# Splitting the first activation load into two transfers with their own semaphores, with the statistics waits and the PE warm-up length adjusted to match

A Trainium2 kernel in raw Bass, reviewed for correctness before it was run.

## The reference

~~~python
import numpy as np
import jax
import jax.numpy as jnp
def _softmax(x, axis=-1):
    return jax.nn.softmax(x, axis=axis)
def _gelu(x):
    return jax.nn.gelu(x, approximate=True)
def _silu(x):
    return jax.nn.silu(x)
def _sigmoid(x):
    return jax.nn.sigmoid(x)
def _layernorm(x, axis=-1, eps=1e-05):
    m = jnp.mean(x, axis=axis, keepdims=True)
    v = jnp.var(x, axis=axis, keepdims=True)
    return (x - m) / jnp.sqrt(v + eps)
def _scatter_add(tgt, idx, src, axis=0):
    return tgt.at[idx].add(src)
def _segment_sum(src, seg, n):
    return jax.ops.segment_sum(src, seg, n)
kernel_name = 'mk_macaron_d1_jaxref_r8_368061'
def setup_inputs(seed: int=0):
    np.random.seed(seed)
    _w = jnp.asarray
    def _L0_attn_setup():
        import jax, jax.numpy as jnp
        import numpy as np
        B, T, D = (8, 512, 128)
        def log_g(x):
            return jnp.where(x >= 0, jnp.log(jnp.maximum(x, 0) + 0.5), -jax.nn.softplus(-x))
        key = jax.random.key(seed)
        kx, kf, ki, kh = jax.random.split(key, 4)
        s = 1.0 / np.sqrt(D).astype(np.float32)
        return {'x': jax.random.normal(kx, (B, T, D), dtype=jnp.float32), 'Wf': jax.random.normal(kf, (D, D), dtype=jnp.float32) * s, 'Wi': jax.random.normal(ki, (D, D), dtype=jnp.float32) * s, 'Wh': jax.random.normal(kh, (D, D), dtype=jnp.float32) * s}
    _L0_attn_in = _L0_attn_setup()
    def _L0_ffn_setup():
        import jax, jax.numpy as jnp
        import numpy as np
        EPS = 1e-08
        def _ternary_linear(x, w):
            alpha = jnp.mean(jnp.abs(w))
            w_t = jnp.sign(w) * (jnp.abs(w) > 0.5 * alpha).astype(w.dtype)
            w_q = w + jax.lax.stop_gradient(w_t - w)
            d = x.shape[-1]
            rms = jnp.sqrt(jnp.sum(x * x, axis=-1, keepdims=True)) / jnp.sqrt(jnp.asarray(d, x.dtype))
            x_norm = x / (rms + EPS)
            return jnp.einsum('bsd,fd->bsf', x_norm, w_q)
        key = jax.random.key(seed)
        k1, k2, k3 = jax.random.split(key, 3)
        d_model, d_ff = (128, 512)
        B, S = (4, 512)
        x = jax.random.normal(k1, (B, S, d_model), dtype=jnp.float32)
        w_up = jax.random.normal(k2, (d_ff, d_model), dtype=jnp.float32) * 0.02
        w_down = jax.random.normal(k3, (d_model, d_ff), dtype=jnp.float32) * 0.02
        return {'x': x, 'w_up': w_up, 'w_down': w_down}
    _L0_ffn_in = _L0_ffn_setup()
    _d = {'L0_attn_x': _L0_attn_in['x'], 'L0_attn_Wf': _L0_attn_in['Wf'], 'L0_attn_Wi': _L0_attn_in['Wi'], 'L0_attn_Wh': _L0_attn_in['Wh'], 'L0_ffn_w_up': _L0_ffn_in['w_up'], 'L0_ffn_w_down': _L0_ffn_in['w_down']}
    _x0 = _d['L0_attn_x']
    _d['L0_attn_x'] = jax.random.normal(jax.random.fold_in(jax.random.key(seed), 1), (32, 256, 128), dtype=_x0.dtype)
    del _x0
    return _d
def reference(L0_attn_x, L0_attn_Wf, L0_attn_Wi, L0_attn_Wh, L0_ffn_w_up, L0_ffn_w_down):
    def _L0_attn_ref(x, Wf, Wi, Wh):
        import jax, jax.numpy as jnp
        import numpy as np
        B, T, D = (8, 512, 128)
        def log_g(x):
            return jnp.where(x >= 0, jnp.log(jnp.maximum(x, 0) + 0.5), -jax.nn.softplus(-x))
        log_f = jax.nn.log_sigmoid(jnp.einsum('btd,ed->bte', x, Wf))
        log_i = jax.nn.log_sigmoid(jnp.einsum('btd,ed->bte', x, Wi))
        log_tilde_h = log_g(jnp.einsum('btd,ed->bte', x, Wh))
        b, t, d = x.shape
        log_h0 = jnp.full((b, 1, d), jnp.log(jnp.float32(0.5)), dtype=x.dtype)
        log_values = jnp.concatenate([log_h0, log_i + log_tilde_h], axis=1)
        a_star = jnp.concatenate([jnp.zeros((b, 1, d), x.dtype), jnp.cumsum(log_f, axis=1)], axis=1)
        log_h0_plus_b_star = jax.lax.associative_scan(jnp.logaddexp, log_values - a_star, axis=1)
        log_h = a_star + log_h0_plus_b_star
        return jnp.exp(log_h)[:, 1:]
    def _L0_ffn_ref(x, w_up, w_down):
        import jax, jax.numpy as jnp
        import numpy as np
        EPS = 1e-08
        def _ternary_linear(x, w):
            alpha = jnp.mean(jnp.abs(w))
            w_t = jnp.sign(w) * (jnp.abs(w) > 0.5 * alpha).astype(w.dtype)
            w_q = w + jax.lax.stop_gradient(w_t - w)
            d = x.shape[-1]
            rms = jnp.sqrt(jnp.sum(x * x, axis=-1, keepdims=True)) / jnp.sqrt(jnp.asarray(d, x.dtype))
            x_norm = x / (rms + EPS)
            return jnp.einsum('bsd,fd->bsf', x_norm, w_q)
        h = jax.nn.gelu(_ternary_linear(x, w_up), approximate=False)
        return _ternary_linear(h, w_down)
    x = L0_attn_x
    x = x + 0.5 * _L0_ffn_ref(_layernorm(x, axis=-1), L0_ffn_w_up, L0_ffn_w_down)
    x = x + _L0_attn_ref(_layernorm(x, axis=-1), L0_attn_Wf, L0_attn_Wi, L0_attn_Wh)
    x = x + 0.5 * _L0_ffn_ref(_layernorm(x, axis=-1), L0_ffn_w_up, L0_ffn_w_down)
    return x
_drawn_inputs = setup_inputs
def setup_inputs(seed=0):
    import zlib
    import numpy as np
    out = dict(_drawn_inputs(seed))
    spreads = {}
    factors = {}
    for name, (base, spread) in spreads.items():
        noise = np.random.default_rng([zlib.crc32(name.encode()), seed]).standard_normal(out[name].shape)
        drawn = base * np.exp(spread * noise) if base else spread * noise
        out[name] = jnp.asarray(drawn.astype(out[name].dtype))
    for name, factor in factors.items():
        out[name] = (out[name] * factor).astype(out[name].dtype)
    return out
~~~

## The kernel before

This version passed the check below.

Parts that the change does not touch are left out, as marked.

~~~python
from contextlib import ExitStack
import concourse.bass as bass
from concourse import mybir
F32 = mybir.dt.float32
F16 = mybir.dt.float16
BF16 = mybir.dt.bfloat16
ALU = mybir.AluOpType
ACT = mybir.ActivationFunctionType
AXIS = mybir.AxisListType
P = 128
TILES = 4
GT = TILES * P
LN_EPS = 1e-5
RMS_EPS = 1e-8
H_SPLIT = 0.5
XN_SPLIT = 4096.0
POOL_TILES = 2
BY_ACT = 4
HALF = P // 2
OFF_DIAGONAL = -float(2 ** 60)
def build_macaron(nc, x_in, w_f, w_i, w_h, w_up, w_down, x_out):
    batch, seq, d = x_in.shape
# ... lines 23 to 25 left out
    groups = tiles // TILES
    assert d == P and chunks == 4 and GT % seq == 0 and groups % 2 == 0
    x_src = x_in.rearrange("b s d -> (b s) d").rearrange("(n p) d -> p n d", p=P)
    x_dst = x_out.rearrange("b s d -> (b s) d").rearrange("(n p) d -> p n d", p=P)
    with ExitStack() as ctx:
        def sb(name, shape, dt=F32):
            return ctx.enter_context(nc.sbuf_tensor(name, shape, dt))
        def sem(name):
            return ctx.enter_context(nc.semaphore(name))
        X = sb("X", [P, tiles, d])
        ident = sb("ident", [P, P])
        ident16 = sb("ident16", [P, P], BF16)
        off_diag = sb("off_diag", [P, TILES, HALF], BF16)
        ones = sb("ones", [P, P])
        half = sb("half", [P, TILES, 3])
        minus_half = sb("minus_half", [P, TILES])
        up_raw = sb("up_raw", [P, chunks, d])
        down_raw = sb("down_raw", [P, dff])
        gate_raw = sb("gate_raw", [P, 3, d])
        magnitude = sb("magnitude", [P, 2, dff])
        signs = sb("signs", [P, 2, dff])
        abs_sum = sb("abs_sum", [P, 2])
        limit = sb("limit", [P, 2])
        up_w = sb("up_w", [P, dff], F16)
        down_w = sb("down_w", [P, chunks, d], F16)
        down_w_half = sb("down_w_half", [P, chunks, d], F16)
        gate_w = sb("gate_w", [P, 3, d])
        st = sb("st", [P, 3, 2, TILES, 6])
        mv = [sb(f"mv{l}", [P, tiles, 4]) for l in range(3)]
        neg_mean = [sb(f"neg_mean{l}", [P, tiles]) for l in range(3)]
        shift = [None, sb("shift1", [P, tiles]), sb("shift2", [P, 2 * TILES])]
        rstd1 = sb("rstd1", [P, tiles])
        scale = [sb("scale0", [P, tiles, 2]), None, sb("scale2", [P, tiles, 2])]
        var_eps = sb("var_eps", [P, 2, TILES])
        root = [sb(f"root{l}", [P, 2, TILES, 4]) for l in range(3)]
        den = [sb(f"den{l}", [P, 2, TILES, 2]) for l in range(3)]
        xn = sb("xn", [P, 2, TILES, d])
        xt_hi = sb("xt_hi", [P, 2, GT], F16)
        xt_lo = sb("xt_lo", [P, 2, GT], F16)
        h_hi = sb("h_hi", [P, 2, chunks, GT], F16)
        h_lo = sb("h_lo", [P, 2, chunks, GT], F16)
        square_junk = sb("square_junk", [P, 2, TILES, P], BF16)
        ssq = sb("ssq", [P, 2, TILES])
        rms = sb("rms", [P, 2, TILES])
        rms_den = sb("rms_den", [P, 4, TILES])
        y_scale = sb("y_scale", [P, 4, TILES])
        xt = sb("xt", [P, 2, GT])
        sig_h = sb("sig_h", [P, 2, GT])
        sig_i = sb("sig_i", [P, 2, GT])
        cand = sb("cand", [P, 2, GT])
        inject = sb("inject", [P, 2, GT])
        hidden = sb("hidden", [P, 2, GT])
        T = ctx.enter_context(nc.psum_tensor("T", [P, GT], F32))
        G = ctx.enter_context(nc.psum_tensor("G", [P, TILES, P], F32))
        U01 = ctx.enter_context(nc.psum_tensor("U01", [P, 2, GT], F32))
        U23 = ctx.enter_context(nc.psum_tensor("U23", [P, 2, GT], F32))
        Y = ctx.enter_context(nc.psum_tensor("Y", [P, 2, TILES, d], F32))
        U = [U01, U23]
        Z = [[U01[:, 0, :], U01[:, 1, :], U23[:, 0, :]],
             [U23[:, 1, :], Y[:, 0].rearrange("p t d -> p (t d)"), Y[:, 1].rearrange("p t d -> p (t d)")]]
        O = G
        def z(g):
            if g == 1:
                return [Z[1][0], Z[0][0], Z[0][1]]
            return [Z[0][0], Z[1][1], Z[0][2]] if g == 2 else Z[g % 2]
        LAST = 2 * groups - 1
        scaled = cand[:, 0, :].rearrange("p (t d) -> p t d", d=d)
        def gram_of(F):
            return T[:].rearrange("p (t e) -> p t e", e=P) if F == LAST else G
        def down_tile(F, t):
            return U[t // 2][:, t % 2, 0:d] if F == LAST else Y[:, F % 2, t, :]
        total = [G[:, 0, 0:1], U23[:, 1, 0:1]]
        x_loaded = [sem(f"x_loaded{g}") for g in range(groups)]
        x_stored = sem("x_stored")
        w_up_loaded, w_down_loaded, w_gate_loaded = sem("w_up_loaded"), sem("w_down_loaded"), sem("w_gate_loaded")
        consts_set, ident_zero, floor_set = sem("consts_set"), sem("ident_zero"), sem("floor_set")
        wsum_done, wtotal_done, limit_done = sem("wsum_done"), sem("wtotal_done"), sem("limit_done")
        mask_done = sem("mask_done")
        signs_done, ternary_done = sem("signs_done"), sem("ternary_done")
        w_turned, gate_taken = sem("w_turned"), sem("gate_taken")
        var_first, den_first, xn_first = sem("var_first"), sem("den_first"), sem("xn_first")
        stats_done = [sem(f"stats_done{l}") for l in range(3)]
        mv_done = [sem(f"mv_done{l}") for l in range(3)]
        var_set = [sem(f"var_set{l}") for l in range(3)]
        root_done = [sem(f"root_done{l}") for l in range(3)]
        den_done = [sem(f"den_done{l}") for l in range(3)]
        rstd_done = [sem(f"rstd_done{l}") for l in range(3)]
        shift_done = [None, sem("shift_done1"), sem("shift_done2")]
        xn_act_ready = sem("xn_act_ready")
        xn_ready, xt_ready, xt_taken, hi_ready = sem("xn_ready"), sem("xt_ready"), sem("xt_taken"), sem("hi_ready")
        up_ready, gelu_done = sem("up_ready"), sem("gelu_done")
        h_hi_done, h_lo_done, w_halved = sem("h_hi_done"), sem("h_lo_done"), sem("w_halved")
        gram_done, ssq_done, rms_ready = sem("gram_done"), sem("ssq_done"), sem("rms_ready")
        rms_den_done, y_scale_done = sem("rms_den_done"), sem("y_scale_done")
        down_done, ffn_added, last_added = sem("down_done"), sem("ffn_added"), sem("last_added")
        scaled_done, pool_added, rows_added = sem("scaled_done"), sem("pool_added"), sem("rows_added")
        last_down = sem("last_down")
        gate_ready, sig_done, cand_done = sem("gate_ready"), sem("sig_done"), sem("cand_done")
        inject_done, scan_done = sem("inject_done"), sem("scan_done")
        turned_back, rnn_added = sem("turned_back"), sem("rnn_added")
        block = ctx.enter_context(nc.Block())
        def cols(g, n=TILES):
            return slice(g * TILES, g * TILES + n)
        def rides_with(F):
            l, k = (0, F) if F < groups else (2, F - groups)
            return (l, k + 5) if k + 5 < groups else None
        def rider(l, g):
            return None if g < 5 else g - 5 if l == 0 else g - 5 + groups
        alone = [F for F in range(2 * groups) if not rides_with(F)]
        def rstd(l, c):
            return rstd1[:, c:c + 1] if l == 1 else scale[l][:, c, 0:1]
        def y_factor(F, t):
            if not rides_with(F):
                return y_scale[:, F % 4, t:t + 1]
            l, g = rides_with(F)
            return scale[l][:, g * TILES + t, 1:2]
        def y_ready(engine, F):
            if rides_with(F):
                l, g = rides_with(F)
                engine.wait_ge(rstd_done[l], g + 1)
            else:
                engine.wait_ge(y_scale_done, alone.index(F) + 1)
        def by_both(n):
            return groups + 2 <= n <= 2 * groups
        def of_ffn(F):
            return F % groups
        def diagonal_by_max(F):
            return F >= 2 * groups - 4 or F == groups - 2
        def last_tile_late(F):
            return 1 <= F < groups - 2 or groups < F < 2 * groups - 5
        def up_within_down(F):
            return 2 * groups - 4 <= F < LAST
        @block.sync
        def _(sp):
            for g in range(groups):
                sp.dma_start(X[:, cols(g), :], x_src[:, cols(g), :]).then_inc(x_loaded[g], 16)
                if g == 1:
                    sp.dma_start(up_raw[:], w_up.rearrange("(c p) d -> p c d", p=P)).then_inc(w_up_loaded, 16)
                    sp.dma_start(down_raw[:], w_down).then_inc(w_down_loaded, 16)
                    for n, w in enumerate((w_h, w_i, w_f)):
                        sp.dma_start(gate_raw[:, n, :], w).then_inc(w_gate_loaded, 16)
            for g in range(groups - 2):
                sp.wait_ge(ffn_added, groups + g + 1)
                sp.dma_start(x_dst[:, cols(g), :], X[:, cols(g), :]).then_inc(x_stored, 16)
            sp.wait_ge(last_added, 1)
            sp.dma_start(x_dst[:, tiles - 4:tiles - 2, :], X[:, tiles - 4:tiles - 2, :]).then_inc(x_stored, 16)
            sp.wait_ge(pool_added, 1)
            sp.dma_start(x_dst[:, tiles - 8:tiles - 6, :], X[:, tiles - 8:tiles - 6, :]).then_inc(x_stored, 16)
            sp.wait_ge(rows_added, 1)
            sp.dma_start(x_dst[:, tiles - 6:tiles - 4, :], X[:, tiles - 6:tiles - 4, :]).then_inc(x_stored, 16)
            sp.wait_ge(x_stored, 16 * (groups + 2))
        @block.gpsimd
        def _(pool):
            eng = nc.gpsimd
            eng.memset(ident[:], 0.0).then_inc(ident_zero, 1)
            eng.memset(ones[:], 1.0).then_inc(consts_set, 1)
            eng.memset(half[:], 0.5).then_inc(consts_set, 1)
            eng.memset(minus_half[:], -0.5).then_inc(consts_set, 1)
            pool.wait_ge(ident_zero, 1)
            eng.affine_select(out=ident[:], in_=ident[:], compare_op=ALU.not_equal, fill=1.0, base=0,
                              pattern=[[-1, P]], channel_multiplier=1).then_inc(consts_set, 1)
            def gram_constants():
                eng.memset(ident16[:], 0.0).then_inc(ident_zero, 1)
                eng.memset(off_diag[:], OFF_DIAGONAL).then_inc(ident_zero, 1)
                pool.wait_ge(ident_zero, 3)
                eng.affine_select(out=ident16[:], in_=ident16[:], compare_op=ALU.not_equal, fill=1.0, base=0,
                                  pattern=[[-1, P]], channel_multiplier=1).then_inc(consts_set, 1)
                for n in range(2):
                    eng.affine_select(out=off_diag[:], in_=off_diag[:], compare_op=ALU.not_equal, fill=0.0, base=-n * HALF,
                                      pattern=[[0, TILES], [-1, HALF]], channel_multiplier=1).then_inc(mask_done, 1)
                    pool.wait_ge(mask_done, n + 1)
            def ln_moments(l, g):
                pool.wait_ge(mv_done[l], g + 1)
                eng.tensor_scalar(mv[l][:, cols(g), 2], mv[l][:, cols(g), 1], RMS_EPS ** 2, LN_EPS * RMS_EPS ** 2,
                                  ALU.mult, ALU.add).then_inc(var_set[l], 1)
                eng.tensor_scalar(neg_mean[l][:, cols(g)], mv[l][:, cols(g), 0], -1.0, 1.0,
                                  ALU.mult, ALU.mult).then_inc(var_set[l], 1)
            def ln_roots(l, g):
                F = rider(l, g)
                w = 2 if F is None else 3
                pool.wait_ge(var_set[l], 2 * (g if l == 0 else g + 1))
                if F is not None:
                    pool.wait_ge(ssq_done, F + 1)
                eng.tensor_tensor(root[l][:, g % 2, :, 0:w], mv[l][:, cols(g), 1:1 + w], half[:, :, 0:w],
                                  ALU.pow).then_inc(root_done[l], 1)
                pool.wait_ge(root_done[l], g + 1)
                if F is None:
                    eng.tensor_tensor(den[l][:, g % 2, :, 0], root[l][:, g % 2, :, 0], root[l][:, g % 2, :, 1],
                                      ALU.add).then_inc(den_done[l], 1)
                else:
                    pool.wait_ge(floor_set, 2)
                    eng.tensor_tensor(den[l][:, g % 2], root[l][:, g % 2, :, 0::2], root[l][:, g % 2, :, 1::2],
                                      ALU.add).then_inc(den_done[l], 1)
            def first_roots():
                pool.wait_ge(var_first, 1)
                eng.tensor_tensor(root[0][:, 0, :, 0:2], mv[0][:, cols(0), 1:3], half[:, :, 0:2], ALU.pow).then_inc(root_done[0], 1)
            def rnn_scales(g):
                pool.wait_ge(var_set[1], 2 * (g + 1))
                eng.tensor_tensor(rstd1[:, cols(g)], var_eps[:, g % 2, :], minus_half[:],
                                  ALU.pow).then_inc(rstd_done[1], 1)
                pool.wait_ge(rstd_done[1], g + 1)
                eng.tensor_tensor(shift[1][:, cols(g)], neg_mean[1][:, cols(g)], rstd1[:, cols(g)],
                                  ALU.mult).then_inc(shift_done[1], 1)
            def norm(n):
                l, g = divmod(n, groups)
                pool.wait_ge(rstd_done[l], g + 1)
# ... lines 232 to 266 left out
            for s in range(3, groups + 12):
                k, r = s, s - groups
                if k < groups - 3:
                    ln_roots(0, k + 3)
                elif k < groups:
                    rms_step(k - 2)
                if r != 1:
# ... lines 274 to 297 left out
            for q in range(groups):
                if 3 <= q < groups - 3:
                    ln_roots(2, q + 3)
                elif groups - 3 <= q:
                    rms_step(groups + q - 2)
                if q + 2 < groups:
# ... lines 304 to 313 left out
        def _(act):
# ... lines 315 to 339 left out
            def norm_tile(n, t):
# ... lines 341 to 344 left out
                eng.activation(xn[:, n % 2, t, :], X[:, c, :], ACT.Identity, bias=shift[l][:, c:c + 1],
                               scale=rstd(l, c)).then_inc(xn_act_ready, 1)
            def gelu(F, part):
                act.wait_ge(up_ready, 2 * F + part + 1)
                eng.activation(U[part][:], U[part][:], ACT.Gelu, scale=1.0 / XN_SPLIT).then_inc(gelu_done, 1)
            def h_high(F, part):
                act.wait_ge(gelu_done, 2 * F + part + 1)
                if F >= 2:
                    act.wait_ge(down_done, F - 1)
                eng.mul(h_hi[:, F % 2, 2 * part:2 * part + 2, :], U[part][:], H_SPLIT).then_inc(h_hi_done, 1)
            def scale_rows(F):
                y_ready(act, F)
# ... lines 357 to 372 left out
            def gate(g, n):
                act.wait_ge(gate_ready, 3 * g + n + 1)
                if n == 1 and g >= 2:
                    act.wait_ge(inject_done, g - 1)
                out = (sig_h[:, g % 2, :], sig_i[:, g % 2, :], z(g)[2])[n]
                eng.activation(out, z(g)[n], ACT.Sigmoid).then_inc(sig_done, 1)
            def turned(n):
                if groups <= n < 2 * groups:
                    copy_turned(n - groups)
                elif n < 3 * groups:
                    high_part(n if n < groups else n - groups)
            def sum_squares(F):
                act.wait_ge(gram_done, F + 1)
                if not rides_with(F) and alone.index(F) >= 2:
                    act.wait_ge(rms_ready, alone.index(F) - 1)
                for t in range(TILES):
# ... lines 389 to 396 left out
            def ffn(F, n_next):
# ... lines 398 to 403 left out
                else:
                    for c in range(2):
                        gelu_chunk(c)
                        h_high_chunk(c)
                if F not in (0, groups) and not diagonal_by_max(F - 1):
                    sum_squares(F - 1)
            weight_magnitude(0)
# ... lines 411 to 471 left out
        def _(pe):
# ... lines 473 to 480 left out
            def turn(n):
# ... lines 482 to 487 left out
                m.then_inc(xt_ready, 1)
            def up(F, part):
                n = F if F < groups else F + groups
                if part == 0:
                    pe.wait_ge(xt_taken, n + 1)
                if F == 0:
                    pe.wait_ge(ternary_done, 1)
                elif F == groups:
                    pe.wait_ge(sig_done, 3 * groups - 4 + 2 * part)
                    pe.wait_ge(cand_done, groups - 1 + part)
                    if part == 1:
                        pe.wait_ge(scan_done, groups - 1)
                else:
                    pe.wait_ge(h_lo_done, 2 * F + part - 1)
                for c in range(2):
                    f0 = (2 * part + c) * P
                    pe.matmul(U[part][:, c, :], up_w[:, f0:f0 + P], xt_hi[:, F % 2, :], start=True, stop=False)
                    m = pe.matmul(U[part][:, c, :], up_w[:, f0:f0 + P], xt_lo[:, F % 2, :], start=False, stop=True)
                m.then_inc(up_ready, 1)
            def gram(F):
                pe.wait_ge(h_lo_done, 2 * F + 2)
                if F == 0:
                    pe.wait_ge(consts_set, 5)
                    pe.wait_ge(mask_done, 2)
                    pe.wait_ge(gate_taken, 1)
                elif F == groups:
                    pe.wait_ge(rnn_added, groups)
                if F >= 1:
                    pe.wait_ge(ssq_done, F)
                mask(F)
                for t in range(TILES):
                    for c in range(chunks):
                        m = products(F, t, c, t == TILES - 1 and c == chunks - 1)
                m.then_inc(gram_done, 1)
            def mask(F):
# ... lines 523 to 525 left out
            def products(F, t, c, last):
                for right in (h_hi, h_lo):
                    for n in range(2):
                        e = slice(t * P + n * HALF, t * P + (n + 1) * HALF)
                        m = pe.matmul(gram_of(F)[n * HALF:(n + 1) * HALF, t, 0:HALF], h_hi[:, F % 2, c, e], right[:, F % 2, c, e],
                                      start=False, stop=last and right is h_lo, tile_position=(0, n * HALF))
                return m
            def last_gram(c):
                pe.wait_ge(h_lo_done, 2 * LAST + max(c, 1))
                if c == 0:
                    mask(LAST)
                for t in range(TILES):
                    m = products(LAST, t, c, t == TILES - 1 and c == chunks - 1)
                if c == chunks - 1:
                    m.then_inc(gram_done, 1)
            def down(F, rows=range(TILES)):
                par = F % 2
                if F == 0:
                    pe.wait_ge(w_halved, 1)
                if 2 <= F < LAST and 0 in rows:
                    pe.wait_ge(ffn_added, F - 1)
                for t in rows:
                    for c in range(chunks):
                        for part, w in ((h_hi, down_w), (h_lo, down_w_half)):
                            m = pe.matmul(down_tile(F, t), part[:, par, c, t * P:(t + 1) * P], w[:, c, :],
                                          start=(c == 0 and part is h_hi), stop=(c == chunks - 1 and part is h_lo))
                    if F == LAST:
                        m.then_inc(last_down, 1)
                if TILES - 1 in rows and F < LAST:
                    m.then_inc(down_done, 1)
            def gate(g, n):
                if n == 0:
                    pe.wait_ge(xt_taken, groups + g + 1)
                if g == 0:
                    pe.wait_ge(h_lo_done, 2 * groups - 1 if n < 2 else 2 * groups)
                elif g == 1:
                    if n == 0:
                        pe.wait_ge(h_lo_done, 2 * groups)
                    elif n == 1:
                        pe.wait_ge(cand_done, 1)
                    else:
                        pe.wait_ge(sig_done, 2)
                elif g == 2:
                    if n == 0:
                        pe.wait_ge(sig_done, 5)
                    elif n == 1:
                        pe.wait_ge(ffn_added, groups - 1)
                    else:
                        pe.wait_ge(scan_done, 1)
                elif g == 3:
                    if n == 0:
                        pe.wait_ge(cand_done, 2)
                    elif n == 1:
                        pe.wait_ge(sig_done, 8)
                    else:
                        pe.wait_ge(ffn_added, groups)
                elif n == 0:
                    pe.wait_ge(cand_done, g - 1)
                    pe.wait_ge(sig_done, 3 * (g - 1))
                    pe.wait_ge(scan_done, g - 1)
                pe.matmul(z(g)[n], gate_w[:, n, :], xt[:, g % 2, :], start=True, stop=True).then_inc(gate_ready, 1)
            def turn_back(g):
                pe.wait_ge(scan_done, g + 1)
                if g == 0:
                    pe.wait_ge(ssq_done, groups)
                else:
                    pe.wait_ge(rnn_added, g)
                for t in range(TILES):
                    m = pe.transpose(O[:, t, :], hidden[:, g % 2, t * P:(t + 1) * P], ident[:])
                m.then_inc(turned_back, 1)
            def keep_busy(out, n):
                for _ in range(n):
                    pe.matmul(out, ones[:], ones[:], start=True, stop=True)
            pe.wait_ge(consts_set, 4)
            keep_busy(U01[:, 0, 0:P], 13)
            pe.wait_ge(w_up_loaded, 16)
            for c in range(chunks):
                m = pe.transpose(Y[:, 0, c, :], up_raw[:, c, :], ident[:])
            m.then_inc(w_turned, 1)
            keep_busy(U01[:, 0, 0:P], 3)
            weight_total(0)
            turn_first()
            pe.wait_ge(w_down_loaded, 16)
            for c in range(chunks):
                m = pe.transpose(Y[:, 1, c, :], down_raw[:, c * P:(c + 1) * P], ident[:])
            m.then_inc(w_turned, 1)
            pe.wait_ge(w_gate_loaded, 48)
            pe.wait_ge(limit_done, 1)
            for n in range(3):
                m = pe.transpose(G[:, n, :], gate_raw[:, n, :], ident[:])
            m.then_inc(w_turned, 1)
            up(0, 0)
            weight_total(1)
            turn(1)
            pe.wait_ge(limit_done, 2)
            up(0, 1)
            keep_busy(Y[:, 0, 0, :], 7)
            for k in range(1, groups):
                up(k, 0)
                turn(k + 1)
                if last_tile_late(k - 2):
                    down(k - 2, [TILES - 1])
                up(k, 1)
                gram(k - 1)
                down(k - 1, range(TILES - 1) if last_tile_late(k - 1) else range(TILES))
            turn(groups + 1)
            for n in range(3):
                gate(0, n)
            gate(1, 0)
            turn(groups + 2)
            gate(1, 1)
            gate(1, 2)
            gram(groups - 1)
            down(groups - 1)
            turn_back(0)
            for r in range(2, groups - 1):
                turn(groups + r + 1)
                for n in range(3):
                    gate(r, n)
                if r < groups - 2:
                    turn_back(r - 1)
            gate(groups - 1, 0)
            turn(2 * groups)
            gate(groups - 1, 1)
            gate(groups - 1, 2)
            up(groups, 0)
            turn_back(groups - 3)
            up(groups, 1)
            turn_back(groups - 2)
            turn(2 * groups + 1)
            pe.wait_ge(sig_done, 3 * groups - 1)
            keep_busy(Y[:, 0, 0, :], 4)
            up(groups + 1, 0)
            turn_back(groups - 1)
            for k in range(1, groups):
                if k > 1 and not up_within_down(groups + k - 1):
                    up(groups + k, 0)
                if k + 1 < groups:
                    turn(2 * groups + k + 1)
                if last_tile_late(groups + k - 2):
                    down(groups + k - 2, [TILES - 1])
                up(groups + k, 1)
                gram(groups + k - 1)
                if up_within_down(groups + k):
                    down(groups + k - 1, range(0, 2))
                    up(groups + k + 1, 0)
                    down(groups + k - 1, range(2, TILES))
                elif k < groups - 1:
                    down(groups + k - 1, range(TILES - 1) if last_tile_late(groups + k - 1) else range(TILES))
            down(LAST - 1, [0])
            last_gram(0)
            last_gram(1)
            last_gram(2)
            down(LAST - 1, [1])
            last_gram(3)
            down(LAST - 1, [2, 3])
            down(LAST)
        @block.vector
        def _(dve):
            vec = nc.vector
            def weight_limit(n):
                dve.wait_ge(wtotal_done, n + 1)
                vec.tensor_scalar(limit[:, n:n + 1], total[n], 0.5 / (dff * d), None, ALU.mult).then_inc(limit_done, 1)
            def ternary(n):
                dve.wait_ge(signs_done, n + 1)
                dve.wait_ge(limit_done, n + 1)
                out = down_w[:].rearrange("p c d -> p (c d)") if n else up_w[:]
                vec.scalar_tensor_tensor(out=out, in0=magnitude[:, n, :], scalar=limit[:, n:n + 1], in1=signs[:, n, :],
                                         op0=ALU.is_gt, op1=ALU.mult).then_inc(ternary_done, 1)
            def stats(l, g, part=range(TILES)):
                dve.wait_ge(x_loaded[g], 16)
                for t in part:
                    m = vec.bn_stats(st[:, l, g % 2, t, :], X[:, g * TILES + t, :])
                if TILES - 1 in part:
                    m.then_inc(stats_done[l], 1)
            def mean_var(l, g):
                dve.wait_ge(stats_done[l], g + 1)
                for t in range(TILES):
                    m = vec.bn_aggr(mv[l][:, g * TILES + t, 0:2], st[:, l, g % 2, t, :])
                m.then_inc(mv_done[l], 1)
            def scales(l, g):
                dve.wait_ge(den_done[l], g if l == 0 else g + 1)
                if rider(l, g) is None:
                    vec.reciprocal(scale[l][:, cols(g), 0], den[l][:, g % 2, :, 0]).then_inc(rstd_done[l], 1)
                else:
                    vec.reciprocal(scale[l][:, cols(g), :], den[l][:, g % 2]).then_inc(rstd_done[l], 1)
            def shift_last(g):
                dve.wait_ge(rstd_done[2], g + 1)
                vec.tensor_tensor(shift[2][:, cols(g)], neg_mean[2][:, cols(g)], scale[2][:, cols(g), 0],
                                  ALU.mult).then_inc(shift_done[2], 1)
            def first_variances():
                dve.wait_ge(mv_done[0], 1)
                vec.tensor_scalar(mv[0][:, cols(0), 2], mv[0][:, cols(0), 1], RMS_EPS ** 2, LN_EPS * RMS_EPS ** 2,
                                  ALU.mult, ALU.add).then_inc(var_first, 1)
            def early_moments(g):
                dve.wait_ge(mv_done[0], g + 1)
                vec.tensor_scalar(mv[0][:, cols(g), 2], mv[0][:, cols(g), 1], RMS_EPS ** 2, LN_EPS * RMS_EPS ** 2,
                                  ALU.mult, ALU.add).then_inc(var_set[0], 1)
                vec.tensor_scalar(neg_mean[0][:, cols(g)], mv[0][:, cols(g), 0], -1.0, None, ALU.mult).then_inc(var_set[0], 1)
            def first_norm():
                dve.wait_ge(root_done[0], 1)
                vec.tensor_tensor(den[0][:, 0, :, 0], root[0][:, 0, :, 0], root[0][:, 0, :, 1],
                                  ALU.add).then_inc(den_first, 1)
                dve.wait_ge(den_first, 1)
                vec.reciprocal(scale[0][:, cols(0), 0], den[0][:, 0, :, 0]).then_inc(rstd_done[0], 1)
                dve.wait_ge(rstd_done[0], 1)
                for t in range(TILES):
                    vec.tensor_scalar(xn[:, 0, t, :], X[:, t, :], mv[0][:, t, 0:1], rstd(0, t),
                                      ALU.subtract, ALU.mult).then_inc(xn_first, 1)
            def low_part(F):
                dve.wait_ge(hi_ready, F + 1)
                vec.scalar_tensor_tensor(out=xt_lo[:, F % 2, :], in0=T[:], scalar=XN_SPLIT, in1=xt_hi[:, F % 2, :],
                                         op0=ALU.mult, op1=ALU.subtract).then_inc(xt_taken, 1)
            def h_low(F, part):
                dve.wait_ge(h_hi_done, 2 * F + part + 1)
                vec.scalar_tensor_tensor(out=h_lo[:, F % 2, 2 * part:2 * part + 2, :], in0=h_hi[:, F % 2, 2 * part:2 * part + 2, :],
                                         scalar=-1.0 / H_SPLIT, in1=U[part][:], op0=ALU.mult, op1=ALU.add).then_inc(h_lo_done, 1)
            def halve_down():
                dve.wait_ge(ternary_done, 2)
                vec.tensor_scalar(down_w_half[:], down_w[:], H_SPLIT, None, ALU.mult).then_inc(w_halved, 1)
            def h_low_chunk(c):
                dve.wait_ge(h_hi_done, 2 * LAST + 2 + c)
                vec.scalar_tensor_tensor(out=h_lo[:, LAST % 2, 2 + c, :], in0=h_hi[:, LAST % 2, 2 + c, :],
                                         scalar=-1.0 / H_SPLIT, in1=U[1][:, c, :], op0=ALU.mult, op1=ALU.add).then_inc(h_lo_done, 1)
            def sum_squares(F):
                dve.wait_ge(gram_done, F + 1)
                dve.wait_ge(rms_ready, alone.index(F) - 1)
                vec.tensor_reduce(ssq[:, F % 2, :], gram_of(F)[:, :, 0:HALF], AXIS.X, ALU.max).then_inc(ssq_done, 1)
            def scale_y(F):
                dve.wait_ge(rms_den_done, alone.index(F) + 1)
                vec.reciprocal(y_scale[:, F % 4, :], rms_den[:, F % 4, :]).then_inc(y_scale_done, 1)
            def add_ffn(F, rows=range(TILES)):
                y_ready(dve, F)
                if F < LAST:
                    dve.wait_ge(down_done, F + 1)
                for t in rows:
                    if F == LAST:
                        dve.wait_ge(last_down, t + 1)
                    xt_ = X[:, of_ffn(F) * TILES + t, :]
                    m = vec.scalar_tensor_tensor(out=xt_, in0=down_tile(F, t), scalar=y_factor(F, t), in1=xt_,
                                                 op0=ALU.mult, op1=ALU.add)
                    if F == LAST and t % 2 == 1:
                        m.then_inc(last_added, 1)
                if F < LAST and TILES - 1 in rows:
                    m.then_inc(ffn_added, 1)
            def add_scaled_rows():
# ... lines 772 to 780 left out
            def scan(g):
# ... lines 782 to 785 left out
                for b in range(GT // seq):
                    part = slice(b * seq, (b + 1) * seq)
                    m = vec.tensor_tensor_scan(hidden[:, g % 2, part], z(g)[2][:, part], inject[:, g % 2, part],
                                               0.5, ALU.mult, ALU.add)
                m.then_inc(scan_done, 1)
# ... lines 791 to 806 left out
            def in_halves(E):
                return rides_with(E) and E % groups >= 2
            def finish_ffn(E):
                if in_halves(E):
# ... lines 811 to 852 left out
            for k in range(2, groups):
# ... lines 854 to 867 left out
                if k == 2:
                    finish_ffn(k - 2)
                    stats(0, k + 5, [3])
                elif k + 5 < groups:
                    stats(0, k + 5)
                if k + 5 < groups:
# ... lines 874 to 951 left out
def kernel(**inputs):
# ... lines 953 to 958 left out
    for name in names:
        a = np.ascontiguousarray(inputs[name])
        arrays[f"in_{name}"] = a
        args.append(nc.dram_tensor(f"in_{name}", a.shape, mybir.dt.from_np(a.dtype), kind="ExternalInput").ap())
    out = nc.dram_tensor("out_x", arrays["in_L0_attn_x"].shape, F32, kind="ExternalOutput").ap()
# ... lines 964 to 966 left out
~~~

## The change

The first group of X is loaded as two DMAs of two tiles each, so that VectorE can start its layer-norm statistics on tiles 0 and 1 while tiles 2 and 3 are still arriving. A new semaphore `x_first` covers the first half, and `x_loaded[0]` now covers the second. `stats` places each wait directly before the first tile that needs it, and keeps a single wait for every other group. The PE warm-up run at the head of the kernel is shortened from 13 to 11 matmuls to fit the earlier start.

~~~diff
--- before.py
+++ after.py
@@ -94,8 +94,9 @@
             return T[:].rearrange("p (t e) -> p t e", e=P) if F == LAST else G
         def down_tile(F, t):
             return U[t // 2][:, t % 2, 0:d] if F == LAST else Y[:, F % 2, t, :]
         total = [G[:, 0, 0:1], U23[:, 1, 0:1]]
+        x_first = sem("x_first")
         x_loaded = [sem(f"x_loaded{g}") for g in range(groups)]
         x_stored = sem("x_stored")
         w_up_loaded, w_down_loaded, w_gate_loaded = sem("w_up_loaded"), sem("w_down_loaded"), sem("w_gate_loaded")
         consts_set, ident_zero, floor_set = sem("consts_set"), sem("ident_zero"), sem("floor_set")
@@ -156,9 +157,11 @@
         def up_within_down(F):
             return 2 * groups - 4 <= F < LAST
         @block.sync
         def _(sp):
-            for g in range(groups):
+            sp.dma_start(X[:, 0:2, :], x_src[:, 0:2, :]).then_inc(x_first, 16)
+            sp.dma_start(X[:, 2:TILES, :], x_src[:, 2:TILES, :]).then_inc(x_loaded[0], 16)
+            for g in range(1, groups):
                 sp.dma_start(X[:, cols(g), :], x_src[:, cols(g), :]).then_inc(x_loaded[g], 16)
                 if g == 1:
                     sp.dma_start(up_raw[:], w_up.rearrange("(c p) d -> p c d", p=P)).then_inc(w_up_loaded, 16)
                     sp.dma_start(down_raw[:], w_down).then_inc(w_down_loaded, 16)
@@ -596,9 +599,9 @@
             def keep_busy(out, n):
                 for _ in range(n):
                     pe.matmul(out, ones[:], ones[:], start=True, stop=True)
             pe.wait_ge(consts_set, 4)
-            keep_busy(U01[:, 0, 0:P], 13)
+            keep_busy(U01[:, 0, 0:P], 11)
             pe.wait_ge(w_up_loaded, 16)
             for c in range(chunks):
                 m = pe.transpose(Y[:, 0, c, :], up_raw[:, c, :], ident[:])
             m.then_inc(w_turned, 1)
@@ -692,10 +695,13 @@
                 out = down_w[:].rearrange("p c d -> p (c d)") if n else up_w[:]
                 vec.scalar_tensor_tensor(out=out, in0=magnitude[:, n, :], scalar=limit[:, n:n + 1], in1=signs[:, n, :],
                                          op0=ALU.is_gt, op1=ALU.mult).then_inc(ternary_done, 1)
             def stats(l, g, part=range(TILES)):
-                dve.wait_ge(x_loaded[g], 16)
                 for t in part:
+                    if g == 0 and t == 0:
+                        dve.wait_ge(x_first, 16)
+                    elif t == part[0] or g == 0 and t == 2:
+                        dve.wait_ge(x_loaded[g], 16)
                     m = vec.bn_stats(st[:, l, g % 2, t, :], X[:, g * TILES + t, :])
                 if TILES - 1 in part:
                     m.then_inc(stats_done[l], 1)
             def mean_var(l, g):
~~~

## The check

The check is the build for the chip, then a run in the instruction-level simulator with its race detector on. The run must end, and the outputs must be finite and agree with the reference within bounds. The ways it can end:

A. it passes
B. a data race: two accesses to the same memory (SBUF, PSUM or DRAM) that nothing orders, a PSUM bank conflict among them
C. a semaphore race: a wait that different increments can meet, or an increment or clear that is not ordered with a wait and can change what the wait sees
D. deadlock or hang: instructions wait on each other for ever, whether the build finds the cycle, the simulator stops, or the run times out
E. NaN or inf turns up in an output or on the way
F. wrong values: finite, but they differ from the reference by more than the check allows
G. a read of memory that was never written or still holds another tile's data, or an access out of bounds
H. the build refuses the kernel: no space, an operand or instruction that the hardware rules do not allow, or a check of the builder such as low-precision accumulation
I. the chip stops the program with an error

## The review, before the run

**Coverage of X by the loads.** The reference's x is (32, 256, 128), so there are 64 tiles and 16 groups. The new code loads `X[:, 0:2, :]` and `X[:, 2:TILES, :]`, then `cols(g)` for `range(1, groups)`. Together these cover tiles 0–1, 2–3 and 4–63, with no gap and no overlap. `x_src` is sliced with the same indices. The three weight loads hang on `if g == 1`, and trip 1 is still in the loop, so `w_up_loaded` and `w_down_loaded` still reach 16 and `w_gate_loaded` still reaches 48.

**Semaphore counts.** `x_first` gets one increment of 16 from one DMA and is waited on at 16. `x_loaded[0]` also gets exactly one increment of 16, now from the second half. The Trainium skill's DMA page warns that two DMAs in flight on one semaphore let a wait pass early. That does not arise here, because the two halves do not share one. The declared semaphores number about 84 with the new one, below the 256 on the core, of which some are reserved.

**Waits in `stats`, case by case.**
- For g = 0 with the full range, t = 0 waits on `x_first`, t = 1 needs nothing more, t = 2 waits on `x_loaded[0]`, and t = 3 follows it. Each `bn_stats` therefore reads only landed tiles.
- For g > 0, the test `t == part[0] or g == 0 and t == 2` parses as `A or (B and C)`. One wait is emitted before the first tile of the part, as before.
- For `stats(0, k + 5, [3])` at k = 2, g is 7 and `part[0]` is 3, so `x_loaded[7]` is waited on.
- A part of group 0 that begins at 1, 2 or 3 would wait on `x_loaded[0]`. Tile 1 alone would have no wait on `x_first` of its own.
- A call for l = 1 or l = 2 with g = 0 would find both waits already satisfied and could not block.

**The place of least trust: other readers of X tiles 0 and 1.** `x_loaded[0]` no longer implies that tiles 0 and 1 have landed, so any engine waiting on it directly would race. In the visible code the only wait on `x_loaded` is in `stats`.
- `first_norm` reads `X[:, t, :]` after `root_done[0]`. That follows `var_first`, `mv_done[0]` and `stats_done[0]`. The `stats_done[0]` increment sits on the t = 3 `bn_stats`, behind both waits.
- ACT's `norm_tile` takes its scale from `rstd(l, c)` and its bias from `shift`, both derived from VectorE's statistics for that `l`. Pool's `norm` waits on `rstd_done[l]`.
- `add_ffn` runs on VectorE, after both waits in its own queue. The store of group 0 waits on `ffn_added` at `groups + 1`.

Every chain passes through VectorE after both waits. The omitted ACT and Pool lines could hold a direct wait, but X has no evident use before normalisation.

**Statistics completion.** `m.then_inc(stats_done[l], 1)` is still on tile 3, and VectorE is strict FIFO, so the wait inserted between t = 1 and t = 2 does not weaken what `mean_var` relies on. Counts per group are unchanged: one increment for each (l, g).

**Deadlock.** SP issues both halves first, with no wait ahead of them. VectorE can block only on a DMA already queued unconditionally. The only new cross-engine edge is VectorE's wait on SP's `x_first` load.

**PE warm-up.** `keep_busy(U01[:, 0, 0:P], 11)` carries no increment, and no count depends on its length. It reads `ones` after `consts_set` reaches 4. Its output is scratch: `up(0, 0)` later writes the same bank with `start=True` on the same engine. Two fewer matmuls change timing only.

**Semaphore races.** No existing semaphore gains a second incrementing engine. The shared counters such as `var_set` and `rstd_done` keep their order.

**Numerics and shapes.** The arithmetic, dtypes and operand shapes are unchanged. The split DMAs keep 128 partitions and 512-byte runs per tile row.

Chances: A 94%, B 2%, C 1%, D 1%, E 0.3%, F 0.7%, G 0.5%, H 0.4%, I 0.1%.

Forecast: A.

## The result

The version passed the check.

## An earlier try

An earlier version of this change failed with a semaphore race:

~~~text
SemaphoreRace: DVE (I-5843) waits for semaphore $100 x_loaded0 >= 16, which can be met by SP (I-52) (incremented it to 16) and also by SP (I-53) (incremented it to 32): on hardware the wait may pass after either.
~~~

From that version to this one:

~~~diff
--- before.py
+++ after.py
@@ -89,18 +89,19 @@
                 return [Z[1][0], Z[0][0], Z[0][1]]
             return [Z[0][0], Z[1][1], Z[0][2]] if g == 2 else Z[g % 2]
         LAST = 2 * groups - 1
         scaled = cand[:, 0, :].rearrange("p (t d) -> p t d", d=d)
         def gram_of(F):
             return T[:].rearrange("p (t e) -> p t e", e=P) if F == LAST else G
         def down_tile(F, t):
             return U[t // 2][:, t % 2, 0:d] if F == LAST else Y[:, F % 2, t, :]
         total = [G[:, 0, 0:1], U23[:, 1, 0:1]]
+        x_first = sem("x_first")
         x_loaded = [sem(f"x_loaded{g}") for g in range(groups)]
         x_stored = sem("x_stored")
         w_up_loaded, w_down_loaded, w_gate_loaded = sem("w_up_loaded"), sem("w_down_loaded"), sem("w_gate_loaded")
         consts_set, ident_zero, floor_set = sem("consts_set"), sem("ident_zero"), sem("floor_set")
         wsum_done, wtotal_done, limit_done = sem("wsum_done"), sem("wtotal_done"), sem("limit_done")
         mask_done = sem("mask_done")
         signs_done, ternary_done = sem("signs_done"), sem("ternary_done")
         w_turned, gate_taken = sem("w_turned"), sem("gate_taken")
         var_first, den_first, xn_first = sem("var_first"), sem("den_first"), sem("xn_first")
@@ -151,21 +152,22 @@
             return F % groups
         def diagonal_by_max(F):
             return F >= 2 * groups - 4 or F == groups - 2
         def last_tile_late(F):
             return 1 <= F < groups - 2 or groups < F < 2 * groups - 5
         def up_within_down(F):
             return 2 * groups - 4 <= F < LAST
         @block.sync
         def _(sp):
-            for g in range(groups):
-                for part in (slice(0, 2), slice(2, TILES)) if g == 0 else (cols(g),):
-                    sp.dma_start(X[:, part, :], x_src[:, part, :]).then_inc(x_loaded[g], 16)
+            sp.dma_start(X[:, 0:2, :], x_src[:, 0:2, :]).then_inc(x_first, 16)
+            sp.dma_start(X[:, 2:TILES, :], x_src[:, 2:TILES, :]).then_inc(x_loaded[0], 16)
+            for g in range(1, groups):
+                sp.dma_start(X[:, cols(g), :], x_src[:, cols(g), :]).then_inc(x_loaded[g], 16)
                 if g == 1:
                     sp.dma_start(up_raw[:], w_up.rearrange("(c p) d -> p c d", p=P)).then_inc(w_up_loaded, 16)
                     sp.dma_start(down_raw[:], w_down).then_inc(w_down_loaded, 16)
                     for n, w in enumerate((w_h, w_i, w_f)):
                         sp.dma_start(gate_raw[:, n, :], w).then_inc(w_gate_loaded, 16)
             for g in range(groups - 2):
                 sp.wait_ge(ffn_added, groups + g + 1)
                 sp.dma_start(x_dst[:, cols(g), :], X[:, cols(g), :]).then_inc(x_stored, 16)
             sp.wait_ge(last_added, 1)
@@ -592,19 +594,19 @@
                 else:
                     pe.wait_ge(rnn_added, g)
                 for t in range(TILES):
                     m = pe.transpose(O[:, t, :], hidden[:, g % 2, t * P:(t + 1) * P], ident[:])
                 m.then_inc(turned_back, 1)
             def keep_busy(out, n):
                 for _ in range(n):
                     pe.matmul(out, ones[:], ones[:], start=True, stop=True)
             pe.wait_ge(consts_set, 4)
-            keep_busy(U01[:, 0, 0:P], 13)
+            keep_busy(U01[:, 0, 0:P], 11)
             pe.wait_ge(w_up_loaded, 16)
             for c in range(chunks):
                 m = pe.transpose(Y[:, 0, c, :], up_raw[:, c, :], ident[:])
             m.then_inc(w_turned, 1)
             keep_busy(U01[:, 0, 0:P], 3)
             weight_total(0)
             turn_first()
             pe.wait_ge(w_down_loaded, 16)
             for c in range(chunks):
@@ -688,22 +690,23 @@
                 dve.wait_ge(wtotal_done, n + 1)
                 vec.tensor_scalar(limit[:, n:n + 1], total[n], 0.5 / (dff * d), None, ALU.mult).then_inc(limit_done, 1)
             def ternary(n):
                 dve.wait_ge(signs_done, n + 1)
                 dve.wait_ge(limit_done, n + 1)
                 out = down_w[:].rearrange("p c d -> p (c d)") if n else up_w[:]
                 vec.scalar_tensor_tensor(out=out, in0=magnitude[:, n, :], scalar=limit[:, n:n + 1], in1=signs[:, n, :],
                                          op0=ALU.is_gt, op1=ALU.mult).then_inc(ternary_done, 1)
             def stats(l, g, part=range(TILES)):
-                dve.wait_ge(x_loaded[g], 16)
                 for t in part:
-                    if g == 0 and t == 2:
-                        dve.wait_ge(x_loaded[g], 32)
+                    if g == 0 and t == 0:
+                        dve.wait_ge(x_first, 16)
+                    elif t == part[0] or g == 0 and t == 2:
+                        dve.wait_ge(x_loaded[g], 16)
                     m = vec.bn_stats(st[:, l, g % 2, t, :], X[:, g * TILES + t, :])
                 if TILES - 1 in part:
                     m.then_inc(stats_done[l], 1)
             def mean_var(l, g):
                 dve.wait_ge(stats_done[l], g + 1)
                 for t in range(TILES):
                     m = vec.bn_aggr(mv[l][:, g * TILES + t, 0:2], st[:, l, g % 2, t, :])
                 m.then_inc(mv_done[l], 1)
             def scales(l, g):
~~~

## Which parts matter

Each of these was run through the same check:

- the change without its part at lines 160 to 160 (from `for g in range(groups):`) of the kernel before: deadlocked ("DeadlockException: Deadlock detected! / simulate(): machine quiescent with 55 timeline(s) still parked — deadlock: /   core 0 I-131: parked on SemWait { wait: SyncWait { sync_type: semaphore, id: 132, ant_name: Some("var_first"), wait_mode: sem_ge_imm, wait_value: Some(1), wait_reg: None }, receive_overhead_ns: 35 }")
- the change without its part at lines 696 to 698 (from `dve.wait_ge(x_loaded[g], 16)`) of the kernel before: passed the check

## Why

The version passed, and two of the comparison runs show how the new semaphore has to be used.

**One semaphore per half.** The earlier try let both halves raise `x_loaded[0]`, with `dve.wait_ge(x_loaded[g], 16)` before the tiles and `dve.wait_ge(x_loaded[g], 32)` at tile 2. The tool rejected the first wait: it "can be met by SP (I-52) (incremented it to 16) and also by SP (I-53) (incremented it to 32)".

The Trainium skill, "DMA: Bandwidth & Descriptors", gives the chip-side reason: up to 16 engines add to the count as each finishes. A total of 16 can therefore mix pieces of two transfers, and neither need be complete. In this version `.then_inc(x_first, 16)` and `.then_inc(x_loaded[0], 16)` each stand on one DMA, so each wait for 16 has one possible source.

**The increment and the wait on `x_first` belong together.** With the load edit left out, `stats` still waits on `x_first`, but no line raises it. In code order, DVE's `dve.wait_ge(x_first, 16)` stands before the `stats_done` increment. `mean_var` waits for `stats_done` and raises `mv_done`, and `first_variances` waits for `mv_done` and raises `var_first`. Pool's `first_roots` then has `pool.wait_ge(var_first, 1)`, the only printed wait on that semaphore.

So Pool waits for DVE, and DVE waits for an increment that nobody issues. That is a starved wait, not a cycle. The message names `var_first`, several steps downstream of the missing increment.

**Tiles 2 and 3.** `elif t == part[0] or g == 0 and t == 2:` puts the wait on `x_loaded[0]` before tile 2. Without its second half, a full-range call of `stats(0, 0)` would read tiles 2 and 3 behind `x_first` alone, which covers only tiles 0 and 1. That slip was not run.

**Other groups.** For g > 0, `t == part[0]` keeps one wait before the first tile of the part, including `stats(0, k + 5, [3])`. As far as their waits are printed, the later readers of group 0 follow both waits, in VectorE's own queue or through `stats_done[0]`, which is raised at tile 3.

**The early wait is not shown to be needed for correctness.** With the `stats` edit left out, DVE waits only on `x_loaded[0]` before all four tiles and never on `x_first`. That version passed.

The DMA page makes this plausible. Both transfers go out from SP, and the partition dimension of 128 gives 16 engines for each. An engine's increment lands only after every earlier write from that engine, so the second DMA's full count can also cover the first DMA's data. In this version the two-step wait is meant to let statistics start earlier; it is not what the check depends on.

**What the evidence does not settle.** Whether the race detector passed that run for this reason is not shown. Whether the order would survive a transfer using fewer engines was not run. Changing `keep_busy` from 13 to 11 was not run on its own; it carries no increment. No timing is shown, so the gain from the earlier start is unmeasured here.

## On a chip

The pass shows no chip timing, so whether the split load and the two fewer warm-up matmuls gain anything on a chip is open; nothing shown measures it. For correctness, the Trainium skill, "DMA: Bandwidth & Descriptors", supports waiting for the full 16 on a semaphore that belongs to one transfer, as each half's wait does here.

## The review in hindsight

The forecast was right. The deciding step was "`x_first` gets one increment of 16 from one DMA and is waited on at 16", followed by the remark that the two halves do not share a semaphore. The earlier try failed on exactly that sharing, so the review closed the right risk with the right argument. The case-by-case reading of the waits in `stats` also held.

One sentence was too strong. The review wrote: "`x_loaded[0]` no longer implies that tiles 0 and 1 have landed, so any engine waiting on it directly would race." It took two DMAs with separate semaphores to be unordered, without asking how many engines each uses. Here both come from SP with 128 partitions, so each uses 16 engines, and each engine's increment follows that engine's earlier writes. The run with the `stats` edit left out had DVE wait only on `x_loaded[0]` before tiles 0 and 1, and it passed. "Would race" was therefore too strong for this check.

The error did not reach the forecast, because the review went on to trace the printed readers of group 0 through VectorE, after both waits.

## What to carry to other kernels

When one load is split in two so that work can start on the first part while the second is still arriving, give each part its own semaphore: raising the old one twice and waiting for 16 and then 32 was reported as a semaphore race. Check that every new wait has an increment that is really issued; when it is missing, the deadlock message may name a semaphore several steps downstream. Before saying that a later DMA's count proves or does not prove an earlier DMA's data, check the issuing queue and the number of engines each uses; where the earlier DMA's data is read, wait for the full count on its own semaphore. Note that a passing run does not show which reason made it pass.
